# A change to a kernel

A Trainium2 kernel in raw Bass. Each change is traced through the code before it is run; then its result is given, and at the end why.

## The inputs

From the reference program:

~~~python
kernel_name = 'mk_gnn_preln_d4_gnn_r32_c1ab6c'
~~~

The reference program's inputs, by name, type and shape:

~~~text
x: float32 [3125, 128]
src: int32 [103125]
dst: int32 [103125]
edge_type_8: int32 [103125]
L0_gnn_W_root: float32 [128, 128]
L0_gnn_W_rel: float32 [128, 128]
L0_gnn_b_rel: float32 [128]
L0_gnn_gamma: float32 [128]
L0_gnn_beta: float32 [128]
L1_gnn_W_self0: float32 [128, 128]
L1_gnn_W_neigh0: float32 [128, 128]
L1_gnn_b0: float32 [128]
L1_gnn_W_self1: float32 [128, 128]
L1_gnn_W_neigh1: float32 [128, 128]
L1_gnn_b1: float32 [128]
L2_gnn_W_src: float32 [128, 128]
L2_gnn_b_src: float32 [128]
L2_gnn_W_dst: float32 [128, 128]
L2_gnn_b_dst: float32 [128]
L2_gnn_att: float32 [8, 16]
L2_gnn_bias_out: float32 [128]
L2_gnn_ln_gamma: float32 [128]
L2_gnn_ln_beta: float32 [128]
L3_gnn_w1: float32 [8, 128, 128]
L3_gnn_sl1: float32 [128, 128]
L3_gnn_b1: float32 [128]
L3_gnn_w2: float32 [8, 128, 128]
L3_gnn_sl2: float32 [128, 128]
L3_gnn_b2: float32 [128]
~~~

## The kernel

This version passes the check below. Parts that the changes do not touch are left out, as marked.

~~~python
from contextlib import ExitStack
import concourse.bass as bass
from concourse import mybir
F32 = mybir.dt.float32
I32 = mybir.dt.int32
F16 = mybir.dt.float16
B16 = mybir.dt.bfloat16
ALU = mybir.AluOpType
ACT = mybir.ActivationFunctionType
AX = mybir.AxisListType
ENG = mybir.EngineType
P = 128
N = 3125
E = 103125
NT = -(-N // P)
NP = NT * P
LAST = N - (NT - 1) * P
ET = -(-E // P)
U = 13
IT = ET // U
PARTS = ((0, 3), (3, 6), (6, 9), (9, 11), (11, U))
W = 4096 + P
PAIRS = 33
PW = PAIRS * P
PIECES = 2 * ET
PT = U
RING = 3
SEG = 4 * P
R = 8
HEADS = 8
HD = P // HEADS
RW = P + HEADS
# ... lines 33 to 35 left out
BIG = 1e30
# ... lines 37 to 40 left out
HI = NT
WD = 4
CELLS = HI * WD
KT = 7
STEPS_OF = 19
SLOTS = STEPS_OF + 1
EPOCHS = 84
MOMENTS_FROM, VARIANCE_AT, ROOT_AT, SHIFT_AT, RELU_FROM = 16, 42, 44, 48, 54
STEPS = EPOCHS * STEPS_OF
QUARTER = STEPS // 4
GROUP = 4
FEW = 8
WINDOWS = EPOCHS // GROUP
SPANNED = GROUP * STEPS_OF + 1
CHUNK = 112
CHUNKS = 7
DST = CHUNK * WD
# ... lines 58 to 63 stand in the diff
    def __init__(self, eng, sem):
        self.eng, self.sem, self.n = eng, sem, 0
    def after(self, *marks):
        if self.n:
            self.eng.wait_ge(self.sem, self.n)
        for sem, n in marks:
            self.eng.wait_ge(sem, n)
        return self.eng
    def need(self, *marks):
        for sem, n in marks:
            self.eng.wait_ge(sem, n)
        return self.eng
    def did(self, ins):
        ins.then_inc(self.sem, 1)
        self.n += 1
        return (self.sem, self.n)
    def now(self):
        return (self.sem, self.n)
class Dma:
    def __init__(self, sem):
        self.sem, self.n = sem, 0
    def did(self, ins):
        ins.then_inc(self.sem, 16)
        self.n += 16
        return (self.sem, self.n)
    def now(self):
        return (self.sem, self.n)
def build(nc, a, out):
    with ExitStack() as ctx:
        def sem(name):
            return ctx.enter_context(nc.semaphore(name))
        def sb(name, shape, dt=F32):
            return ctx.enter_context(nc.sbuf_tensor(name, shape, dt))
        V = Lane(nc.vector, sem("s_dve"))
        A = Lane(nc.scalar, sem("s_act"))
        T = Lane(nc.tensor, sem("s_pe"))
        G = Lane(nc.gpsimd, sem("s_pool"))
# ... lines 101 to 110 left out
        X = sb("X", [P, NT, P])
        H = sb("H", [P, NT, P])
        trio = sb("trio", [P, 3 * NP])
        HT = trio[:, 0:NP]
        B1T = trio[:, NP:2 * NP]
# ... lines 116 to 124 left out
        pairrow = sb("pairrow", [1, IT + 1, 16], I32)
        pieceidx = sb("piece_column", [P, PT], I32)
# ... lines 127 to 132 left out
        iota_i = sb("iota_i", [P, P], I32)
        iota = sb("iota", [P, P])
        ident = sb("ident", [P, P])
        ones = sb("ones", [P, P])
        zeros = sb("zeros", [P, 512], F16)
# ... lines 138 to 151 left out
        sums = ctx.enter_context(nc.psum_tensor("sums", [P, BANKS * 512], F32))
        pb = [sums[:, i * 512:(i + 1) * 512] for i in range(BANKS)]
        bank = sums[:, :].rearrange("p (j c) -> p j c", c=512)
        def dram(name, shape, dt=F32):
            return nc.dram_tensor(name, shape, dt, kind="Internal").ap()
        adj = dram("adj", [P, (KT * P + SPANNED) * CELLS])
# ... lines 158 to 163 stand in the diff
        s_in = Dma(sem("s_in"))
        s_x = Dma(sem("s_x"))
        s_par = Dma(sem("s_par"))
        mz = V.did(V.after().memset(X[:, NT - 1, :], 0.0))
# ... lines 168 to 170 left out
        d0z = V.did(V.after().memset(d0[:, ET:ET + U + 1], 0))
        V.did(V.after().memset(zeros[:, :], 0.0))
        onz = V.did(V.after().memset(ones[:, :], 1.0))
        dense = ExitStack()
        def tmp(stack, name, shape, dt=F32):
            return stack.enter_context(nc.sbuf_tensor(name, shape, dt))
        ground = ExitStack()
        arena = tmp(ground, "chunk_and_window", [P, CHUNK * CELLS])
        los = tmp(dense, "edge_lo", [P, EPOCHS, STEPS_OF], F16)
# ... lines 180 to 232 stand in the diff
            s_par.did(nc.sync.dma_start(bcol[n][:, :], a[k].rearrange("(d a) -> d a", a=1)))
        s_par.did(nc.sync.dma_start(bfull["L2_att"][:, :],
                                    a["L2_gnn_att"].rearrange("h (a c) -> a (h c)", a=1).to_broadcast([P, P])))
        for dst, k in ((bfull["L1_b0"], "L1_gnn_b0"), (bfull["L1_b1"], "L1_gnn_b1"),
                       (b_sd[:, 0:P], "L2_gnn_b_src"), (b_sd[:, RW:RW + P], "L2_gnn_b_dst"),
# ... lines 238 to 370 stand in the diff
        for j, n in enumerate(raw):
            A.did(nc.scalar.activation(Wt[n][:, :], pb[4][:, j * P:(j + 1) * P], ACT.Copy))
        wt_ready = A.now()
        last_evac = {b: wt_ready for b in (4, 5, 6, 7)}
# ... lines 375 to 443 left out
            return V.did(V.after().scalar_tensor_tensor(out=st["shift"][:, lo:hi], in0=st["sum"][:, lo:hi], scalar=-0.5,
                                                        in1=st["rstd"][:, lo:hi], op0=ALU.mult, op1=ALU.mult))
# ... lines 446 to 449 left out
        def relu_tiles(tiles):
            for t in tiles:
                m = A.did(nc.scalar.activation(H[:, t, :], X[:, t, :], ACT.Relu, bias=st["shift"][:, t:t + 1],
                                               scale=st["rstd"][:, t:t + 1]))
# ... lines 454 to 473 left out
        s_tab = Dma(sem("s_tab"))
# ... lines 475 to 488 left out
        def sum_in_banks(table, index, ready, at_close):
# ... lines 490 to 513 left out
            def add_tiles():
                nc.tensor.wait_ge(*placed)
                place = places(0)
                for i in range(IT):
# ... lines 518 to 528 left out
                    if i < IT - 1:
                        place = places(i + 1)
# ... lines 531 to 558 left out
        def turn_bank(j, src, folded, add):
            T.need(folded[j])
            tiles = tiles_of_bank(j)
            for i, t in enumerate(tiles):
                m = T.did(nc.tensor.transpose(pb[j][:, i * P:(i + 1) * P], src[:, t * P:(t + 1) * P], ident[:, :]))
            last_evac[j] = add(pb[j][:, 0:len(tiles) * P], tiles, m)
            return tiles
# ... lines 566 to 598 stand in the diff
                    first_norm["variance"] = rows_variance(0, NT)
                if e == SHIFT_AT:
# ... lines 601 to 614 stand in the diff
                    nc.tensor.wait_ge(eout_n, e - 1)
                for j in range(4):
                    nc.tensor.matmul(half[:, j * 512:j * 512 + SLOTS // 4 * CELLS], zeros[:, 0:P],
                                     zeros[:, 0:SLOTS // 4 * CELLS], start=True, stop=False)
                nc.tensor.wait_ge(ehot_n, e + 1)
                places = place.pop(e)
                for k in range(STEPS_OF):
                    if e % GROUP == 2 and k == FEW:
                        places = places + places_of(e, FEW, SLOTS)
                    m = nc.tensor.matmul(half[:, bass.ds(places[k], CELLS)], hot_lo[e % 2][:, :, k], hot_cell[e % 2][:, k // 2, :, k % 2],
                                         start=False, stop=False)
# ... lines 626 to 631 stand in the diff
                    nc.tensor.wait_ge(eout_n, e)
                    m = nc.tensor.matmul(half[:, 0:CELLS], ident[:, :],
                                     filled[(e - 1) // GROUP % 2][:, bass.ds(places[STEPS_OF], CELLS)],
                                     start=False, stop=True)
                m.then_inc(ebuilt_n, 1)
                if e + 1 < EPOCHS and e % GROUP == GROUP - 1:
# ... lines 638 to 651 stand in the diff
                for g in range(GROUP):
                    e = w * GROUP + g
                    if e == 1:
                        nc.scalar.wait_ge(*wiped[0])
                    nc.scalar.wait_ge(ebuilt_n, e + 1)
                    if e:
                        nc.scalar.wait_ge(eout_n, e)
                    nc.scalar.activation(
                        filled[w % 2][:, bass.ds(at[g], SLOTS * CELLS)].rearrange("p (a c) -> p a c", a=4),
                        bank[:, (e % 2) * 4:(e % 2) * 4 + 4, 0:SLOTS // 4 * CELLS], ACT.Copy).then_inc(eout_n, 1)
                    if e == ROOT_AT:
# ... lines 663 to 673 stand in the diff
                    nc.sync.wait_ge(s_adj, 16 * w)
                    nc.sync.wait_ge(ebuilt_n, GROUP * w + 1)
                    load_chunk(0, 1)
                nc.sync.wait_ge(eout_n, GROUP * (w + 1))
# ... lines 678 to 692 stand in the diff
        build.close()
        dense.close()
        dense = ExitStack()
        AT = tmp(dense, "sumsT", [P, NP])
        held[0] = tmp(dense, "adj_chunk", [P, CHUNK, HI, WD])
        dsum = B1T[:, NP - DST:NP].rearrange("p (b w) -> p b w", w=WD)
        nc.sync.wait_ge(s_adj, 16 * WINDOWS)
        nc.sync.wait_ge(eout_n, EPOCHS)
        nc.sync.wait_ge(ehot_n, EPOCHS)
        nc.sync.wait_ge(ebuilt_n, EPOCHS)
# ... lines 703 to 750 left out
        drained = aggregate(range(CHUNKS), 1, H, [A.now(), A.now()], keep, degrees)
        load_chunk(0, 0, T.now(), V.now())
        summed = A.now()
        def index_work():
# ... lines 755 to 759 left out
            place, firsts = offrow[0:1, :, 0:U], d0row[0:1, :, 0:U]
# ... lines 761 to 776 left out
            V.did(V.after().tensor_tensor(edge_of["begun"], t, d0[:, 0:ET], ALU.add))
        def places_of(place, firsts):
            V.did(V.after().tensor_scalar(place, firsts, float(STRIDE), None, ALU.is_ge))
            for j in range(2, BANKS):
                V.did(V.after().scalar_tensor_tensor(out=place, in0=firsts, scalar=float(j * STRIDE),
                                                     in1=place, op0=ALU.is_ge, op1=ALU.add))
            V.did(V.after().scalar_tensor_tensor(out=place, in0=place, scalar=float(P),
                                                 in1=firsts, op0=ALU.mult, op1=ALU.add))
            return V.did(V.after().tensor_scalar(place, place, float(BANKS * 512 - P), None, ALU.min))
# ... lines 786 to 794 left out
                count_tiles("begun", 2 * n - 2)
                count_tiles("begun", 2 * n - 1)
        def while_second(n):
            if n == 0:
                count_tiles("begun", 10)
# ... lines 800 to 804 left out
        for c in range(NCH):
# ... lines 806 to 811 left out
            last_evac[b] = A.did(nc.scalar.activation(B1T[:, s], pb[b][:, 0:CH], ACT.Identity,
                                                      bias=bcol["L0_b_rel"][:, 0:1]))
# ... lines 814 to 820 left out
        V.did(V.after().tensor_tensor(bn["scale"][:, :], bn["rstd"][:, :], bcol["L0_gamma"][:, :], ALU.mult))
        V.did(V.after().scalar_tensor_tensor(out=bn["shift"][:, :], in0=mean, scalar=-1.0, in1=bn["scale"][:, :],
                                             op0=ALU.mult, op1=ALU.mult))
        m = V.did(V.after().tensor_tensor(bn["shift"][:, :], bn["shift"][:, :], bcol["L0_beta"][:, :], ALU.add))
# ... lines 825 to 827 left out
        for b, tiles in groups():
            m = A.did(nc.scalar.activation(cols_of(HT, tiles), cols_of(B1T, tiles), ACT.Relu, bias=bn["shift"][:, 0:1],
                                           scale=bn["scale"][:, 0:1]))
# ... lines 831 to 850 left out
        s_one = Dma(sem("s_scale_ones"))
        for lo, n in ((0, P), (P, P), (2 * P, PW * HEADS // P - 2 * P)):
# ... lines 853 to 855 left out
        s_last = Dma(sem("s_tile_last"))
        s_last.did(nc.sync.dma_start(edge_of["ended"].bitcast(I32), a["dst_last"].to_broadcast([P, ET])))
        T.need(h)
        drained = aggregate((6, 0, 1, 2, 3, 4, 5), 1, H, [A.now(), A.now()], keep_mean, after=while_first)
# ... lines 860 to 897 left out
        drained = aggregate((5, 0, 1, 2, 3, 4, 6), 1, H, [A.now(), A.now()], keep_mean, after=second_products)
# ... lines 899 to 915 left out
        both = work[:, 0:NT * 2 * RW].rearrange("p (t d) -> p t d", d=2 * RW)
# ... lines 917 to 919 left out
        scale = rl[:, 1, 0:PAIRS * HEADS].rearrange("p (j h) -> p j h", h=HEADS)
# ... lines 921 to 961 left out
        V.did(V.after().tensor_tensor(pairnode[:, :], paircol[:, :], below["begun"][:, :], ALU.subtract))
# ... lines 963 to 965 left out
        V.did(V.after().tensor_tensor(whole[:, :], below["begun"][:, :], below["ended"][:, :], ALU.subtract))
# ... lines 967 to 969 left out
        V.did(V.after().scalar_tensor_tensor(out=pairrel[:, :], in0=pairrel[:, :], scalar=1.0, in1=whole[:, :],
                                             op0=ALU.add, op1=ALU.mult))
# ... lines 972 to 975 left out
        s_pd = Dma(sem("s_piece_dst"))
# ... lines 977 to 983 left out
        QUART = U * P // 4
        spread = pb[1][:, 0:QUART]
# ... lines 986 to 997 left out
        s_rows = [[sem(f"s_rows{j}_{c}") for c in range(len(PARTS))] for j in range(RING)]
# ... lines 999 to 1001 left out
        s_ends = Dma(sem("s_ends"))
# ... lines 1003 to 1015 left out
        def load_round(r):
# ... lines 1017 to 1029 left out
            nc.sync.dma_start(flags[:, r % 2, :], seg_tile[r * U:(r + 1) * U, :]).then_inc(s_flag[r % 2], 16)
# ... lines 1031 to 1035 left out
        def feed_rounds():
            nc.sync.wait_ge(*s_seg.now())
# ... lines 1038 to 1059 left out
        def turn_alphas(r):
            nc.tensor.wait_ge(alpha_n, r + 1)
            nc.tensor.transpose(pb[4][:, P:P + KH], alpha[:, :], ident[0:KH, 0:KH]).then_inc(bt_n, 1)
# ... lines 1063 to 1074 left out
        def turn_logits(r):
            nc.tensor.wait_ge(lg_n, NPARTS * (r + 1))
            nc.tensor.matmul(pb[4][0:KH, 0:P], line[:, :], ident[:, :], start=True, stop=False)
            nc.tensor.matmul(pb[4][0:KH, 0:P], lgs[:, :], ident[:, :], start=False, stop=True).then_inc(lt_n, 1)
# ... lines 1079 to 1127 left out
        def positive_part(r, c):
# ... lines 1129 to 1135 left out
            nc.scalar.activation(rl[:, c, 0:(hi - lo) * P].rearrange("p (k d) -> p k d", d=P), ev[:, :, 0:P],
                                 ACT.Relu, scale=0.8).then_inc(rl_n, 1)
        def put_sums(r, c, at):
# ... lines 1139 to 1141 left out
            for k in range(lo, hi):
                if r or k:
                    nc.scalar.wait_ge(out_n, r * U + k)
                nc.scalar.activation(pairs[:, bass.ds(at[k], P)], pb[6 + q % 2][:, (k - lo) * P:(k - lo + 1) * P],
                                     ACT.Copy).then_inc(out_n, 1)
        def move_rounds():
# ... lines 1148 to 1150 left out
            for r in range(IT + 1):
                if r:
                    at = nc.values_load_multi_w_load_instructions(
                        pairrow[0:1, r - 1, 0:U], engines=(ENG.Activation,), min_val=0, max_val=PW - P,
                        skip_runtime_bounds_check_because="made on the chip from the tiles' first nodes")[1]
                if r < IT:
                    nc.scalar.wait_ge(flag_n, r + 1)
                    nc.scalar.activation(firsts[:, :], pb[5][0:KH, 0:P], ACT.Copy).then_inc(first_n, 1)
# ... lines 1159 to 1179 left out
        def turned_hots(r, j):
# ... lines 1181 to 1183 left out
            nc.vector.tensor_scalar(hotT[r % 2][:, j * QUART:(j + 1) * QUART], spread, paircol[:, 0:1], None,
                                    ALU.is_equal).then_inc(hotT_n, 1)
# ... lines 1186 to 1494 left out
    src, dst, typ = (np.ascontiguousarray(inputs[n]) for n in ("src", "dst", "edge_type_8"))
    src = np.concatenate([src, np.zeros(pad, src.dtype)])
# ... lines 1497 to 1521 left out
~~~

## The check

Each version is built for the chip and then run in the instruction-level simulator with its race detector on. The run must end, and the outputs must be finite and agree with the reference within bounds. A version can fail by a data race, a semaphore race, a deadlock, NaN or inf, wrong values, a read of memory that it has not written, or a refusal by the build. The simulator fills memory that was never written with NaN and refuses most reads of bytes that still belong to an earlier tile. The race detector takes semaphore waits and drains, with what follows from them, as order. Queue order serves between TensorE's matmuls and transposes, except in the row-tile case below; on another engine it does not order a compute instruction's write after an earlier compute instruction's read, whatever the distance. It also counts as data races, when nothing orders them, two engines on one PSUM bank and 32-partition quadrant, reads included; two matmuls from different row tiles of one tiling mode into one bank and quadrant; and two Pool instructions in which different Q7 cores both read or both write the same 16 partitions, the cores being counted from each operand's start partition. A wait on an engine's compute instruction covers its earlier compute instructions. Most reads of SBUF or PSUM bytes last written under another tensor's name are refused, padding included.

## Change 1, to the kernel above

~~~diff
--- before.py
+++ after.py
@@ -58,6 +58,11 @@
 BLOCKS = CHUNK * CHUNKS
 assert (WINDOWS - 1) * GROUP * STEPS_OF - (ET - 1) >= CHUNK and RELU_FROM + NT <= EPOCHS
 assert EPOCHS % GROUP == 0 and STEPS % 4 == 0 and STEPS >= ET + BLOCKS - 1 and KT * P >= BLOCKS
+BEGUN = ((0, 4), (0, KT), (0, KT), (0, KT))
+HELD = ((0, 4), (0, KT), (0, KT), (3, KT))
+SIGNED = 4
+MIDDLE = N // 2
+assert QUARTER <= 4 * P and 3 * QUARTER - (BLOCKS - 1) >= 3 * P and BLOCKS * WD - (BLOCKS - 1) > N - ET and MIDDLE < 1567
 assert BLOCKS * WD >= N and SLOTS % 4 == 0 and SLOTS // 4 * CELLS <= 512
 assert PIECES <= PT * P and N + ET + P - 1 <= PW and ET % U == 0 and ET * P >= E and CH * 4 <= 2048
 class Lane:
@@ -158,6 +163,7 @@
         xs_t, xd_t = dram("xs_t", [NP, RW]), dram("xd_t", [W, RW])
         rel_t = [dram(f"rel_table{j}", [R * NP, P]) for j in (0, 1)]
         rel_tile = dram("rel_tile", [KT * P, P], F16)
+        step_row = dram("step_row", [1, STEPS + 1 + EPOCHS], F16)
         seg_tile = dram("seg_tile", [KT * P, SEG])
         piece_t = dram("piece_t", [HEADS, ET, 4])
         scale_t = dram("scale_t", [PW, HEADS])
@@ -180,53 +186,139 @@
         cells = tmp(dense, "edge_cell", [P, EPOCHS, SLOTS], F16)
         iota_lo = tmp(dense, "iota_lo", [P, P, STEPS_OF], F16)
         iota_cell = tmp(dense, "iota_cell", [P, CELLS, 2], F16)
-        steprow = tmp(dense, "steprow", [1, EPOCHS, 32], I32)
+        steprow = tmp(dense, "steprow", [EPOCHS, 32], I32)
         dstf = invdeg[:, 4 * P:(4 + KT) * P].rearrange("p (k e) -> p k e", e=P)
         relf = invdeg[:, (4 + KT) * P:(4 + 2 * KT) * P].bitcast(F16)[:, 0:KT * P].rearrange("p (k e) -> p k e", e=P)
         twice = invdeg[:, (4 + 2 * KT) * P:(4 + 3 * KT) * P].rearrange("p (k e) -> p k e", e=P)
-        seg = HT[:, 0:KT * 3 * P].rearrange("p (k a e) -> p k a e", k=KT, a=3)
+        seg = H[:, :, :].rearrange("p t d -> p (t d)")[:, 0:KT * 3 * P].rearrange("p (k a e) -> p k a e", k=KT, a=3)
         epochrow = tmp(dense, "epochrow", [1, WINDOWS, 16], I32)
         windowrow = tmp(dense, "windowrow", [1, WINDOWS], I32)
         early = ExitStack()
         srow = arena[:, 0:KT * P].bitcast(I32).rearrange("p (k e) -> p k e", e=P)
         lower = arena[:, KT * P:KT * P + KT * ET // 2].bitcast(B16)
-        past = arena[:, 3720:3720 + KT * STEPS // 2].bitcast(B16).rearrange("p (k s) -> p k s", s=STEPS)
+        past = arena[:, 3720:3720 + KT * STEPS // 2].bitcast(F16).rearrange("p (k s) -> p k s", s=STEPS)
         iota_si = arena[:, 3720 + KT * STEPS // 2:3720 + KT * STEPS // 2 + STEPS].bitcast(I32)
         drow = tmp(early, "dst_rows", [P, KT, P], I32)
         dlast = tmp(early, "dst_last", [P, ET], I32)
-        hi_i = tmp(early, "hi_i", [P, 2, KT, P], I32)
-        digits = tmp(early, "digits", [P, 4, KT, P], B16)
+        hi_i = tmp(early, "hi_i", [P, KT, P], I32)
+        digits = tmp(early, "digits", [P, 3, KT, P], F16)
         at_tile = past
-        ones16 = tmp(early, "ones16", [P, P], B16)
+        ones16 = tmp(early, "ones16", [P, P], F16)
         iota_s = tmp(early, "iota_s", [P, STEPS], F16)
         ts = tmp(early, "step_tile", [P, STEPS], F16)
         iota_ci = tmp(early, "iota_ci", [P, CELLS], I32)
+        centre = tmp(early, "centre", [P, 1])
         pid_i = tmp(early, "pid_i", [P, KT], I32)
         pid = tmp(early, "pid", [P, KT])
+        minus_pid = tmp(early, "minus_pid", [P, KT])
         first_d = tmp(early, "block_first", [P, KT])
+        before_d = tmp(early, "block_before", [P, SIGNED])
         starts = tmp(early, "block_starts", [P, KT])
-        bs = B1T[:, 0:STEPS]
-        rels = iota_si[:, :].bitcast(F32)
-        inside = lower[:, 0:2 * STEPS].bitcast(F32)
+        bs = tmp(early, "step_block", [2, STEPS + 1 + EPOCHS], F16)
+        offsets = tmp(early, "offsets", [2, 2])
+        offset_rows = tmp(early, "offset_rows", [2, 2, P], F16)
+        far = iota_si[:, :].bitcast(F32)
         b0 = tmp(early, "epoch_block", [1, EPOCHS])
-        nc.sync.wait_ge(*d0z)
-        s_tabin, s_dlast = Dma(sem("s_tabin")), Dma(sem("s_dst_last"))
+        joint = tmp(early, "epoch_steps", [EPOCHS, SLOTS], F16)
+        jr, turns = tmp(early, "step_slot", [EPOCHS, STEPS_OF]), tmp(early, "slot_bank", [EPOCHS, STEPS_OF])
+        s_tabin, s_dlast, s_raw = Dma(sem("s_tabin")), Dma(sem("s_dst_last")), Dma(sem("s_raw_weights"))
+        s_rowed, s_joint = Dma(sem("s_step_rows")), Dma(sem("s_epoch_firsts"))
         s_dlast.did(nc.sync.dma_start(dlast[:, :], a["dst_last"].to_broadcast([P, ET])))
         s_tabin.did(nc.sync.dma_start(srow[:, :, :], a["src_rows"]))
         s_tabin.did(nc.sync.dma_start(drow[:, :, :], a["dst_rows"]))
         s_tabin.did(nc.sync.dma_start(twice.bitcast(I32), a["next_rows"]))
-        nc.sync.wait_ge(*mz)
-        s_x.did(nc.sync.dma_start(X[:, 0:NT - 1, :], a["x"][0:(NT - 1) * P, :].rearrange("(t p) d -> p t d", p=P)))
-        s_x.did(nc.sync.dma_start(X[0:LAST, NT - 1, :], a["x"][(NT - 1) * P:N, :]))
         raw = {"L1_s0": a["L1_gnn_W_self0"], "L1_n0": a["L1_gnn_W_neigh0"],
                "L1_s1": a["L1_gnn_W_self1"], "L1_n1": a["L1_gnn_W_neigh1"]}
         wraw = {n: invdeg[:, j * P:(j + 1) * P] for j, n in enumerate(raw)}
         for n, src in raw.items():
-            s_par.did(nc.sync.dma_start(wraw[n], src))
+            s_raw.did(nc.sync.dma_start(wraw[n], src))
+        nc.sync.wait_ge(*mz)
+        s_x.did(nc.sync.dma_start(X[:, 0:NT - 1, :], a["x"][0:(NT - 1) * P, :].rearrange("(t p) d -> p t d", p=P)))
+        s_x.did(nc.sync.dma_start(X[0:LAST, NT - 1, :], a["x"][(NT - 1) * P:N, :]))
         for dst, k in ((Wt["L0_rel"], "L0_gnn_W_rel"), (Wt["L0_root"], "L0_gnn_W_root"),
                        (w_sd[:, 0:P], "L2_gnn_W_src"), (w_sd[:, RW:RW + P], "L2_gnn_W_dst"),
                        (Wt["L3_sl1"], "L3_gnn_sl1"), (Wt["L3_sl2"], "L3_gnn_sl2")):
             s_par.did(nc.sync.dma_start(dst[:, :], a[k]))
+        pio = G.did(G.after().iota(pid_i[:, :], pattern=[[P, KT]], base=0, channel_multiplier=1))
+        sio = G.did(G.after().iota(iota_si[:, :], pattern=[[1, STEPS]], base=0, channel_multiplier=0))
+        io = G.did(G.after().iota(iota_i[:, :], pattern=[[1, P]], base=0, channel_multiplier=0))
+        cio = G.did(G.after().iota(iota_ci[:, :], pattern=[[1, CELLS]], base=1, channel_multiplier=0))
+        G.did(G.after().memset(ident[:, :], 0.0))
+        idn = G.did(G.after().affine_select(out=ident[:, :], in_=ident[:, :], compare_op=ALU.not_equal, fill=1.0,
+                                            base=0, pattern=[[-1, P]], channel_multiplier=1))
+        paired = G.did(G.after().iota(pairrow[:, :, :], pattern=[[U, IT + 1], [1, 16]], base=0, channel_multiplier=0))
+        G.did(G.after().iota(pieceidx[:, :], pattern=[[P, PT]], base=0, channel_multiplier=1))
+        def quarter(j):
+            return slice(j * QUARTER, (j + 1) * QUARTER)
+        V.did(V.after().memset(cells[:, :, STEPS_OF:SLOTS], 0.0))
+        V.did(V.after(pio).tensor_copy(pid[:, :], pid_i[:, :]))
+        V.did(V.after().tensor_scalar(first_d[:, :], pid[:, :], float(WD), None, ALU.mult))
+        bef = V.did(V.after().tensor_scalar(before_d[:, :], first_d[:, KT - SIGNED:KT], -0.5, None, ALU.add))
+        V.did(V.after().tensor_scalar(minus_pid[:, :], pid[:, :], -1.0, None, ALU.mult))
+        for j in (0, 1):
+            V.did(V.after().tensor_scalar(offsets[:, j:j + 1], pid[0:2, 0:1], float(MIDDLE + 2 * WD + j), -float(WD),
+                                          ALU.mult, ALU.add))
+            V.did(V.after().tensor_scalar(offset_rows[:, j, :], ones[0:2, :], offsets[:, j:j + 1], None, ALU.mult))
+        V.did(V.after().memset(ones16[:, :], 1.0))
+        V.did(V.after().memset(centre[:, :], -(WD - 1) / 2.0))
+        blocked = V.did(V.after().memset(bs[:, :], 1.0))
+        ios = A.did(A.after(sio).activation(iota_s[:, :], iota_si[:, :], ACT.Copy))
+        A.did(A.after(io).activation(iota[:, :], iota_i[:, :], ACT.Copy))
+        A.did(A.after(cio).activation(iota_cell[:, :, :], iota_ci[:, :].unsqueeze(2).to_broadcast([P, CELLS, 2]), ACT.Copy))
+        A.need(s_dlast.now(), bef)
+        for g in range(SIGNED):
+            at = (KT - SIGNED + g) * ET
+            signed = A.did(nc.scalar.activation(lower[:, at:at + ET], dlast[:, :], ACT.Sign, bias=before_d[:, g:g + 1],
+                                                scale=-1.0, accum_out=starts[:, KT - SIGNED + g:KT - SIGNED + g + 1]))
+        A.need(s_tabin.now())
+        centred = A.did(nc.scalar.activation(digits[:, 1], drow[:, :, :], ACT.Copy, bias=-float(MIDDLE)))
+        A.did(nc.scalar.activation(dstf[:, :, :], drow[:, :, :], ACT.Copy))
+        copied = A.did(nc.scalar.activation(twice, twice.bitcast(I32), ACT.Copy))
+        V.after(s_dlast.now())
+        for g in range(KT - SIGNED):
+            V.did(nc.vector.tensor_scalar(lower[:, g * ET:(g + 1) * ET], dlast[:, :], first_d[:, g:g + 1], 0.0,
+                                          ALU.is_lt, ALU.add, accum_out=starts[:, g:g + 1]))
+        V.did(V.need(s_tabin.now()).tensor_scalar(hi_i[:, :, :], srow[:, :, :], 7, None, ALU.arith_shift_right))
+        last = starts[:, KT - SIGNED:KT]
+        V.did(V.after(signed).tensor_scalar(last, last, float(ET), 0.5, ALU.add, ALU.mult))
+        begun = V.did(V.after().scalar_tensor_tensor(out=starts[:, :], in0=starts[:, :], scalar=float(ET - 1), in1=pid[:, :],
+                                                     op0=ALU.min, op1=ALU.add))
+        T.need(begun)
+        for _ in range(4):
+            nc.tensor.matmul(pb[7][:, :], zeros[:, 0:P], zeros[:, :], start=True, stop=True)
+        V.after(ios)
+        passed = []
+        for half in (0, 2):
+            for g in range(KT):
+                lo, hi = (half + (half == 0 and g >= BEGUN[0][1])) * QUARTER, (half + 2) * QUARTER
+                m = V.did(nc.vector.tensor_scalar(past[:, g, lo:hi], iota_s[:, lo:hi], starts[:, g:g + 1], None, ALU.is_ge))
+            passed.append(m)
+        counted = []
+        for j, (lo, hi) in enumerate(BEGUN):
+            T.need(passed[j // 2])
+            for g in range(lo, hi):
+                m = nc.tensor.matmul(pb[j][:, 0:QUARTER], ones16[:, :], past[:, g, quarter(j)],
+                                     start=(g == lo), stop=(g == hi - 1))
+            counted.append(T.did(m))
+        A.did(A.after().activation(iota_lo[:, :, :], iota[:, :].unsqueeze(2).to_broadcast([P, P, STEPS_OF]), ACT.Copy))
+        A.need(blocked)
+        bsd = []
+        for j in range(4):
+            A.need(counted[j])
+            bsd.append(A.did(nc.scalar.activation(bs[0:1, quarter(j)], pb[j][0:1, 0:QUARTER], ACT.Copy)))
+        A.did(nc.scalar.activation(bs[0:1, STEPS:STEPS + 1], pb[0][0:1, 0:1], ACT.Copy))
+        based = A.did(A.after().activation(
+            bs[0:1, STEPS + 1:STEPS + 1 + EPOCHS].rearrange("p (w g) -> p w g", g=GROUP),
+            bs[0:1, 0:STEPS].rearrange("p (w k) -> p w k", k=GROUP * STEPS_OF)[:, :, 0:1].to_broadcast([1, WINDOWS, GROUP]),
+            ACT.Copy))
+        nc.sync.wait_ge(*based)
+        steps_of = bs[0:1, 0:STEPS].rearrange("p (e k) -> p e k", k=STEPS_OF)
+        s_rowed.did(nc.sync.dma_start(step_row[0:1, :], bs[0:1, :]))
+        nc.sync.wait_ge(*s_rowed.now())
+        s_joint.did(nc.sync.dma_start(joint[:, 0:STEPS_OF],
+                                      step_row[0:1, 0:STEPS].rearrange("a (e k) -> (a e) k", k=STEPS_OF)))
+        s_joint.did(nc.sync.dma_start(joint[:, STEPS_OF:SLOTS],
+                                      step_row[0:1, STEPS:STEPS + EPOCHS].rearrange("a (e k) -> (a e) k", k=1)))
         s_par.did(nc.sync.dma_start(wrel[:, :, :], a["L3_gnn_w1"].rearrange("r d e -> d r e")))
         for n, k in (("L0_b_rel", "L0_gnn_b_rel"), ("L0_gamma", "L0_gnn_gamma"), ("L0_beta", "L0_gnn_beta"),
                      ("L3_b1", "L3_gnn_b1"), ("L3_b2", "L3_gnn_b2")):
@@ -238,133 +330,92 @@
                        (bfull["L2_bias_out"], "L2_gnn_bias_out"), (bfull["L2_ln_gamma"], "L2_gnn_ln_gamma"),
                        (bfull["L2_ln_beta"], "L2_gnn_ln_beta")):
             s_par.did(nc.sync.dma_start(dst[:, :], a[k].rearrange("(a d) -> a d", a=1).to_broadcast([P, P])))
+        nc.sync.wait_ge(*d0z)
         s_in.did(nc.sync.dma_start(srcs[:, 0:ET], a["src_col"]))
         s_in.did(nc.sync.dma_start(relidx[:, 0:ET], a["type_col"]))
         s_in.did(nc.sync.dma_start(rel[:, 0:ET].bitcast(I32), a["dst_col"]))
         s_in.did(nc.sync.dma_start(d0[:, 0:ET], a["dst_first"].to_broadcast([P, ET])))
         s_in.did(nc.sync.dma_start(pieced[:, :], a["piece_col"]))
-        pio = G.did(G.after().iota(pid_i[:, :], pattern=[[P, KT]], base=0, channel_multiplier=1))
-        sio = G.did(G.after().iota(iota_si[:, :], pattern=[[1, STEPS]], base=0, channel_multiplier=0))
-        io = G.did(G.after().iota(iota_i[:, :], pattern=[[1, P]], base=0, channel_multiplier=0))
-        cio = G.did(G.after().iota(iota_ci[:, :], pattern=[[1, CELLS]], base=1, channel_multiplier=0))
-        G.did(G.after().memset(ident[:, :], 0.0))
-        idn = G.did(G.after().affine_select(out=ident[:, :], in_=ident[:, :], compare_op=ALU.not_equal, fill=1.0,
-                                            base=0, pattern=[[-1, P]], channel_multiplier=1))
-        paired = G.did(G.after().iota(pairrow[:, :, :], pattern=[[U, IT + 1], [1, 16]], base=0, channel_multiplier=0))
-        G.did(G.after().iota(pieceidx[:, :], pattern=[[P, PT]], base=0, channel_multiplier=1))
-        ios = A.did(A.after(sio).activation(iota_s[:, :], iota_si[:, :], ACT.Copy))
-        iof = A.did(A.after(io).activation(iota[:, :], iota_i[:, :], ACT.Copy))
-        A.did(A.after(cio).activation(iota_cell[:, :, :], iota_ci[:, :].unsqueeze(2).to_broadcast([P, CELLS, 2]), ACT.Copy))
-        A.did(A.after().activation(iota_lo[:, :, :], iota[:, :].unsqueeze(2).to_broadcast([P, P, STEPS_OF]), ACT.Copy))
-        V.did(V.after().memset(cells[:, :, STEPS_OF:SLOTS], 0.0))
-        V.did(V.after(pio).tensor_copy(pid[:, :], pid_i[:, :]))
-        V.did(V.after().tensor_scalar(first_d[:, :], pid[:, :], float(WD), None, ALU.mult))
-        V.did(V.after().memset(ones16[:, :], 1.0))
-        V.after(s_dlast.now())
-        for g in range(KT):
-            m = V.did(nc.vector.tensor_scalar(lower[:, g * ET:(g + 1) * ET], dlast[:, :], first_d[:, g:g + 1], 0.0,
-                                              ALU.is_lt, ALU.add, accum_out=starts[:, g:g + 1]))
-        V.did(V.after().scalar_tensor_tensor(out=starts[:, :], in0=starts[:, :], scalar=float(ET - 1), in1=pid[:, :],
-                                             op0=ALU.min, op1=ALU.add))
-        V.after(ios)
-        for g in range(KT):
-            m = V.did(nc.vector.tensor_scalar(past[:, g, :], iota_s[:, :], starts[:, g:g + 1], None, ALU.is_ge))
-        T.need(m)
+        def tiles_of_steps(j):
+            lo, hi = HELD[j]
+            V.did(V.need(counted[j]).scalar_tensor_tensor(out=ts[:, quarter(j)], in0=pb[j][:, 0:QUARTER], scalar=-1.0,
+                                                          in1=iota_s[:, quarter(j)], op0=ALU.add, op1=ALU.subtract))
+            V.after()
+            for k in range(lo, hi):
+                m = V.did(nc.vector.tensor_scalar(at_tile[:, k, quarter(j)], ts[:, quarter(j)], minus_pid[:, k:k + 1], None,
+                                                  ALU.is_equal))
+            return m
+        found = [tiles_of_steps(0)]
+        both = V.did(V.after(centred).scalar_tensor_tensor(out=digits[:, 2], in0=hi_i[:, :, :], scalar=float(WD),
+                                                           in1=digits[:, 1], op0=ALU.mult, op1=ALU.add))
+        within = V.did(nc.vector.scalar_tensor_tensor(out=digits[:, 0], in0=hi_i[:, :, :], scalar=-float(P),
+                                                      in1=srow[:, :, :], op0=ALU.mult, op1=ALU.add))
+        found += [tiles_of_steps(j) for j in (1, 2, 3)]
+        def look(b, j, plane, offset=None):
+            lo, hi = HELD[j]
+            for k in range(lo, hi):
+                m = nc.tensor.matmul(pb[b][:, 0:QUARTER], digits[:, plane, k, :], at_tile[:, k, quarter(j)],
+                                     start=(k == lo), stop=(k == hi - 1 and offset is None))
+            if offset is not None:
+                m = nc.tensor.matmul(pb[b][:, 0:QUARTER], offset_rows[:, offset, :], bs[:, quarter(j)], start=False, stop=True)
+            return T.did(m)
+        def cells_of_quarter(j):
+            return V.did(V.need(spread[j], placed_c[j]).scalar_tensor_tensor(
+                out=cells[:, 21 * j:21 * j + 21, 0:STEPS_OF], in0=far[:, quarter(j)].rearrange("p (e k) -> p e k", k=STEPS_OF),
+                scalar=WD * WD / 4.0, in1=pb[j][:, 0:QUARTER].rearrange("p (e k) -> p e k", k=STEPS_OF),
+                op0=ALU.is_lt, op1=ALU.mult))
+        ehot_n, estep_n, ebuilt_n, eout_n = sem("s_epoch_hots"), sem("s_epoch_steps"), sem("s_epoch_built"), sem("s_epoch_out")
+        LO, CELL = P * STEPS_OF // 2, SLOTS * CELLS // 2
+        hot_lo = [t[:, 0:LO].bitcast(F16).rearrange("p (l k) -> p l k", k=STEPS_OF) for t in (B1T, HT)]
+        hot_cell = [t[:, LO:LO + CELL].bitcast(F16).rearrange("p (g c k) -> p g c k", c=CELLS, k=2) for t in (B1T, HT)]
+        def compare_epoch(e):
+            nc.vector.tensor_tensor(hot_lo[e % 2][:, :, :], iota_lo[:, :, :],
+                                    los[:, e, :].unsqueeze(1).to_broadcast([P, P, STEPS_OF]), ALU.is_equal)
+            couples = cells[:, e, :].rearrange("p (g k) -> p g k", k=2)
+            nc.vector.tensor_tensor(hot_cell[e % 2][:, :, :, :],
+                                    iota_cell[:, :, :].unsqueeze(1).to_broadcast([P, SLOTS // 2, CELLS, 2]),
+                                    couples.unsqueeze(2).to_broadcast([P, SLOTS // 2, CELLS, 2]),
+                                    ALU.is_equal).then_inc(ehot_n, 1)
+        placed_d, placed_c, spread, lod, celled = [], [], [], [], []
         for j in range(4):
-            for g in range(KT):
-                counted = nc.tensor.matmul(pb[j][:, 0:QUARTER], ones16[:, :], past[:, g, j * QUARTER:(j + 1) * QUARTER],
-                                           start=(g == 0), stop=(g == KT - 1))
-        counted = T.did(counted)
-        def quarters(t):
-            return t.rearrange("p (j c) -> p j c", c=QUARTER)
-        V.did(V.after(s_tabin.now()).tensor_scalar(hi_i[:, 0], srow[:, :, :], 7, None, ALU.arith_shift_right))
-        hs = V.did(V.after().tensor_scalar(hi_i[:, 1], drow[:, :, :], 7, None, ALU.arith_shift_right))
-        A.did(A.after(hs).activation(digits[:, 1], hi_i[:, 0], ACT.Copy))
-        A.did(A.after().activation(digits[:, 3], hi_i[:, 1], ACT.Copy, scale=float(P)))
-        V.did(V.after().scalar_tensor_tensor(out=digits[:, 0], in0=hi_i[:, 0], scalar=-float(P), in1=srow[:, :, :],
-                                             op0=ALU.mult, op1=ALU.add))
-        dg = V.did(V.after().scalar_tensor_tensor(out=digits[:, 2], in0=hi_i[:, 1], scalar=-float(P), in1=drow[:, :, :],
-                                                  op0=ALU.mult, op1=ALU.add))
-        V.did(V.after(counted).tensor_scalar(quarters(bs[:, :]), bank[:, 0:4, 0:QUARTER], -1.0, None, ALU.add))
-        bsd = V.now()
-        V.did(V.after().tensor_tensor(ts[:, :], iota_s[:, :], bs[:, :], ALU.subtract))
-        V.after()
-        for k in range(KT):
-            m = V.did(nc.vector.tensor_scalar(at_tile[:, k, :], ts[:, :], pid[:, k:k + 1], None, ALU.is_equal))
-        G.need(s_tabin.now(), m)
-        G.did(G.after().tensor_copy(twice, twice.bitcast(I32)))
-        G.did(G.after().tensor_copy(dstf[:, :, :], drow[:, :, :]))
-        G.did(G.after().memset(seg[:, :, 1, 0:1], 1.0))
-        G.did(G.after().tensor_tensor(seg[:, :, 1, 1:P], dstf[:, :, 1:P], dstf[:, :, 0:P - 1], ALU.subtract))
-        G.did(G.after().tensor_scalar(seg[:, :, 0, :], seg[:, :, 1, :], 1.0, -BIG, ALU.min, ALU.mult))
-        G.did(G.after().tensor_scalar(seg[:, :, 1, :], seg[:, :, 1, :], 1.0, -1.0, ALU.min, ALU.mult))
-        G.did(G.after().tensor_scalar(seg[:, :, 2, :], seg[:, :, 1, :], 1.0, None, ALU.add))
-        G.did(G.after().memset(seg[:, :, 1, P - 1:P], -BIG))
-        G.did(G.after().tensor_copy(seg[:, :, 1, 0:P - 1], seg[:, :, 0, 1:P]))
-        G.did(G.after().tensor_tensor(twice, twice, dstf, ALU.subtract))
-        G.did(G.after().tensor_scalar(twice, twice, 1.0, 1.0, ALU.min, ALU.add))
-        relled = G.did(G.after().tensor_tensor(relf, dstf[:, :, :],
-                                               dstf[:, :, 0:1].to_broadcast([P, KT, P]), ALU.subtract))
-        s_seg = Dma(sem("s_segments"))
-        nc.sync.wait_ge(*relled)
-        s_seg.did(nc.sync.dma_start(rel_tile.rearrange("(k p) e -> p k e", p=P), relf))
-        s_seg.did(nc.sync.dma_start(seg_tile[:, 3 * P:SEG].rearrange("(k p) s -> p k s", p=P), twice))
-        s_seg.did(nc.sync.dma_start(seg_tile[:, 0:3 * P].rearrange("(k p) s -> p k s", p=P),
-                                    seg[:, :, :, :].rearrange("p k a e -> p k (a e)")))
-        T.need(m, A.now(), dg)
-        for b, terms in ((4, (0,)), (0, (1,))):
-            for j in range(4):
-                for k in range(KT):
-                    m = nc.tensor.matmul(pb[b + j][:, 0:QUARTER], digits[:, terms[0], k, :],
-                                         at_tile[:, k, j * QUARTER:(j + 1) * QUARTER],
-                                         start=(k == 0), stop=(k == KT - 1))
-            looked = T.did(m)
-            if b == 4:
-                lod = A.did(A.after(looked).activation(los[:, :, :].rearrange("p e k -> p (e k)")
-                                                       .rearrange("p (j c) -> p j c", c=QUARTER),
-                                                       bank[:, 4:8, 0:QUARTER], ACT.Copy))
-        T.need(lod)
-        for j in range(4):
-            for k in range(KT):
+            T.need(found[j], centred)
+            if j > 1:
+                T.need(lod[j - 2], spread[j - 2])
+            placed_d.append(look(4 + j, j, 1, 0))
+            T.need(both, bsd[j])
+            placed_c.append(look(j, j, 2, 1))
+            T.need(within)
+            if j > 1:
+                T.need(celled[j - 2])
+            looked = look((6, 7, 4, 5)[j], j, 0)
+            A.need(placed_d[j])
+            spread.append(A.did(nc.scalar.activation(far[:, quarter(j)], pb[4 + j][:, 0:QUARTER], ACT.Square,
+                                                     bias=centre[:, 0:1])))
+            A.need(looked)
+            lod.append(A.did(nc.scalar.activation(los[:, 21 * j:21 * j + 21, :].rearrange("p e k -> p (e k)"),
+                                                  pb[(6, 7, 4, 5)[j]][:, 0:QUARTER], ACT.Copy)))
+            celled.append(cells_of_quarter(j))
+            if j == 1:
+                V.after(lod[0])
+                compare_epoch(0)
+                V.need(s_joint.now())
+                V.did(nc.vector.tensor_scalar(jr[:, :], joint[:, 0:STEPS_OF], joint[:, 0:1], None, ALU.subtract))
+                V.did(nc.vector.tensor_scalar(steprow[:, STEPS_OF:SLOTS], joint[:, 0:1], joint[:, STEPS_OF:SLOTS],
+                                              float(CELLS), ALU.subtract, ALU.mult))
+                V.did(V.after().tensor_scalar(turns[:, :], jr[:, :], float(SLOTS // 4), None, ALU.is_ge))
                 for q in (2, 3):
-                    m = nc.tensor.matmul(pb[4 + j][:, 0:QUARTER], digits[:, q, k, :],
-                                         at_tile[:, k, j * QUARTER:(j + 1) * QUARTER],
-                                         start=(k == 0 and q == 2), stop=(k == KT - 1 and q == 3))
-        dsts = T.did(m)
-        def by_epoch(t):
-            return t.rearrange("p (e k) -> p e k", k=STEPS_OF)
-        bs0 = bs[0:1, :].rearrange("p (e k) -> p e k", k=STEPS_OF)
-        jr = rels[0:1, :].rearrange("p (e k) -> p e k", k=STEPS_OF)
-        step = steprow[0:1, :, 0:STEPS_OF]
-        V.did(V.after().tensor_copy(b0[:, :], bs0[:, :, 0]))
-        V.did(V.after().tensor_tensor(jr, bs0, b0[:, :].unsqueeze(2).to_broadcast([1, EPOCHS, STEPS_OF]), ALU.subtract))
-        V.did(V.after().tensor_scalar(step, jr, float(SLOTS // 4), None, ALU.is_ge))
-        for q in (2, 3):
-            V.did(V.after().scalar_tensor_tensor(out=step, in0=jr, scalar=float(q * SLOTS // 4), in1=step,
-                                                 op0=ALU.is_ge, op1=ALU.add))
-        V.did(V.after().tensor_scalar(jr, jr, float(CELLS), None, ALU.mult))
-        V.did(V.after().scalar_tensor_tensor(out=step, in0=step, scalar=float(512 - SLOTS // 4 * CELLS), in1=jr,
-                                             op0=ALU.mult, op1=ALU.add))
-        b0w = b0[:, :].rearrange("p (w g) -> p w g", g=GROUP)
-        V.did(V.after().tensor_scalar(b0[:, :], b0[:, :], float(CELLS), None, ALU.mult))
-        V.did(V.after().tensor_copy(windowrow[:, :], b0w[:, :, 0]))
-        V.did(V.after().tensor_tensor(epochrow[0:1, :, 0:GROUP], b0w,
-                                      b0w[:, :, 0:1].to_broadcast([1, WINDOWS, GROUP]), ALU.subtract))
-        carry = steprow[0:1, :, STEPS_OF:STEPS_OF + 1].rearrange("p (w g) k -> p w (g k)", g=GROUP)
-        V.did(V.after().tensor_copy(carry[:, :, 1:GROUP], epochrow[0:1, :, 1:GROUP]))
-        V.did(V.after().memset(carry[:, 0:1, 0:1], 0))
-        stepped = V.did(V.after().tensor_tensor(carry[:, 1:WINDOWS, 0], b0w[:, 1:WINDOWS, 0], b0w[:, 0:WINDOWS - 1, 0],
-                                                ALU.subtract))
-        V.did(V.after(dsts).scalar_tensor_tensor(out=quarters(rels), in0=quarters(bs[:, :]), scalar=-float(WD),
-                                                 in1=bank[:, 4:8, 0:QUARTER], op0=ALU.mult, op1=ALU.add))
-        V.did(V.after().tensor_scalar(inside, rels, 0.0, None, ALU.is_ge))
-        V.did(V.after().scalar_tensor_tensor(out=inside, in0=rels, scalar=float(WD), in1=inside,
-                                             op0=ALU.is_lt, op1=ALU.mult))
-        V.did(V.after(looked).scalar_tensor_tensor(out=quarters(rels), in0=bank[:, 0:4, 0:QUARTER], scalar=float(WD),
-                                                   in1=quarters(rels), op0=ALU.mult, op1=ALU.add))
-        celled = V.did(V.after().scalar_tensor_tensor(out=cells[:, :, 0:STEPS_OF], in0=by_epoch(rels),
-                                                      scalar=1.0, in1=by_epoch(inside), op0=ALU.add, op1=ALU.mult))
-        T.need(idn, s_par.now(), celled)
+                    V.did(V.after().scalar_tensor_tensor(out=turns[:, :], in0=jr[:, :], scalar=float(q * SLOTS // 4),
+                                                         in1=turns[:, :], op0=ALU.is_ge, op1=ALU.add))
+                V.did(V.after().tensor_scalar(jr[:, :], jr[:, :], float(CELLS), None, ALU.mult))
+                stepped = V.did(V.after().scalar_tensor_tensor(
+                    out=steprow[:, 0:STEPS_OF], in0=turns[:, :], scalar=float(512 - SLOTS // 4 * CELLS), in1=jr[:, :],
+                    op0=ALU.mult, op1=ALU.add))
+                b0w = b0[:, :].rearrange("p (w g) -> p w g", g=GROUP)
+                V.did(nc.vector.tensor_scalar(b0[:, :], steps_of[:, :, 0], -1.0, float(CELLS), ALU.add, ALU.mult))
+                V.did(V.after().tensor_copy(windowrow[:, :], b0w[:, :, 0]))
+                windowed = V.did(V.after().tensor_tensor(epochrow[0:1, :, 0:GROUP], b0w,
+                                                         b0w[:, :, 0:1].to_broadcast([1, WINDOWS, GROUP]), ALU.subtract))
+        T.need(idn, s_raw.now(), lod[2])
         for j, n in enumerate(raw):
             tw = T.did(nc.tensor.transpose(pb[4][:, j * P:(j + 1) * P], wraw[n], ident[:, :]))
         A.need(tw)
@@ -566,33 +617,34 @@
         early.close()
         build = ExitStack()
         filled = [tmp(build, "adj_window", [P, SPANNED * CELLS]), arena[:, 0:SPANNED * CELLS]]
-        LO, CELL = P * STEPS_OF // 2, SLOTS * CELLS // 2
-        hot_lo = [t[:, 0:LO].bitcast(F16).rearrange("p (l k) -> p l k", k=STEPS_OF) for t in (B1T, HT)]
-        hot_cell = [t[:, LO:LO + CELL].bitcast(F16).rearrange("p (g c k) -> p g c k", c=CELLS, k=2) for t in (B1T, HT)]
         G.need(V.now(), T.now(), A.now())
         wiped = [G.did(nc.gpsimd.memset(filled[j][:, SLOTS * CELLS * (1 - j):], 0.0)) for j in (0, 1)]
-        ehot_n, estep_n, ebuilt_n, eout_n = sem("s_epoch_hots"), sem("s_epoch_steps"), sem("s_epoch_built"), sem("s_epoch_out")
+        G.need(copied)
+        G.did(G.after().memset(seg[:, :, 1, 0:1], 1.0))
+        G.did(G.after().tensor_tensor(seg[:, :, 1, 1:P], dstf[:, :, 1:P], dstf[:, :, 0:P - 1], ALU.subtract))
+        G.did(G.after().tensor_scalar(seg[:, :, 0, :], seg[:, :, 1, :], 1.0, -BIG, ALU.min, ALU.mult))
+        G.did(G.after().tensor_scalar(seg[:, :, 1, :], seg[:, :, 1, :], 1.0, -1.0, ALU.min, ALU.mult))
+        G.did(G.after().tensor_scalar(seg[:, :, 2, :], seg[:, :, 1, :], 1.0, None, ALU.add))
+        G.did(G.after().memset(seg[:, :, 1, P - 1:P], -BIG))
+        G.did(G.after().tensor_copy(seg[:, :, 1, 0:P - 1], seg[:, :, 0, 1:P]))
+        G.did(G.after().tensor_tensor(twice, twice, dstf, ALU.subtract))
+        G.did(G.after().tensor_scalar(twice, twice, 1.0, 1.0, ALU.min, ALU.add))
+        relled = G.did(G.after().tensor_tensor(relf, dstf[:, :, :],
+                                               dstf[:, :, 0:1].to_broadcast([P, KT, P]), ALU.subtract))
+        s_seg = Dma(sem("s_segments"))
         s_adj = sem("s_adj_stored")
         root_n = sem("s_first_root")
         s_held = [Dma(sem("s_chunk0")), Dma(sem("s_chunk1"))]
         held = [None, arena[:, :].rearrange("p (b h w) -> p b h w", h=HI, w=WD)]
         first_norm = {}
         def compare_epochs():
-            V.after()
-            for e in range(EPOCHS):
-                if e == 1:
-                    V.need(s_seg.now())
+            V.after(lod[3])
+            for e in range(1, EPOCHS):
                 if e == MOMENTS_FROM:
                     V.need(s_x.now())
                 if e > 1:
                     nc.vector.wait_ge(estep_n, e - 1)
-                nc.vector.tensor_tensor(hot_lo[e % 2][:, :, :], iota_lo[:, :, :],
-                                        los[:, e, :].unsqueeze(1).to_broadcast([P, P, STEPS_OF]), ALU.is_equal)
-                couples = cells[:, e, :].rearrange("p (g k) -> p g k", k=2)
-                nc.vector.tensor_tensor(hot_cell[e % 2][:, :, :, :],
-                                        iota_cell[:, :, :].unsqueeze(1).to_broadcast([P, SLOTS // 2, CELLS, 2]),
-                                        couples.unsqueeze(2).to_broadcast([P, SLOTS // 2, CELLS, 2]),
-                                        ALU.is_equal).then_inc(ehot_n, 1)
+                compare_epoch(e)
                 if MOMENTS_FROM <= e < MOMENTS_FROM + NT:
                     tile_moments(X, [e - MOMENTS_FROM])
                 if e == VARIANCE_AT:
@@ -601,14 +653,14 @@
                     first_norm["shift"] = rows_shift(0, NT, (root_n, 1))
         def places_of(e, lo, hi):
             place = nc.values_load_multi_w_load_instructions(
-                steprow[0:1, e, lo:hi], engines=(ENG.PE,), min_val=0, max_val=(SPANNED - 1) * CELLS,
+                steprow[e:e + 1, lo:hi], engines=(ENG.PE,), min_val=0, max_val=(SPANNED - 1) * CELLS,
                 skip_runtime_bounds_check_because="made on the chip from counts")[1]
             return [nc.s_assert_within(v, 0, 2048 - CELLS, skip_runtime_bounds_check_because="made on the chip")
                     for v in place[:STEPS_OF - lo]] + list(place[STEPS_OF - lo:])
         def count_edges():
-            T.need(stepped, A.now())
-            place = {n: places_of(n, 0, SLOTS) for n in (0, 1)}
-            place[2] = places_of(2, 0, FEW)
+            T.need(stepped)
+            place = {0: places_of(0, 0, SLOTS)}
+            T.need(celled[3], A.now())
             for e in range(EPOCHS):
                 half = sums[:, (e % 2) * 2048:(e % 2 + 1) * 2048]
                 if e > 1:
@@ -626,6 +678,8 @@
                 m.then_inc(estep_n, 1)
                 for j in range(1 if e else 0, 4):
                     m = nc.tensor.matmul(half[:, j * 512:j * 512 + 1], zeros[:, 0:P], zeros[:, 0:1], start=False, stop=True)
+                if e == 0:
+                    place.update({1: places_of(1, 0, SLOTS), 2: places_of(2, 0, FEW)})
                 if e % GROUP == 2:
                     place[e + 1] = places_of(e + 1, 0, SLOTS)
                 if e:
@@ -638,14 +692,12 @@
                     place.update((n, places_of(n, 0, SLOTS)) for n in (e + 1, e + 2))
                     place[e + 3] = places_of(e + 3, 0, FEW)
         def move_out():
-            A.need(stepped)
+            A.need(windowed, celled[3])
             for w in range(WINDOWS):
                 at = nc.values_load_multi_w_load_instructions(
                     epochrow[0:1, w, 0:GROUP], engines=(ENG.Activation,), min_val=0,
                     max_val=(SPANNED - SLOTS) * CELLS, skip_runtime_bounds_check_because="made on the chip from counts")[1]
-                if w == 0:
-                    nc.scalar.wait_ge(*relled)
-                elif w == 1:
+                if w == 1:
                     nc.scalar.wait_ge(*wiped[1])
                 elif w:
                     nc.scalar.wait_ge(s_adj, 16 * (w - 1))
@@ -663,11 +715,11 @@
                         A.need(first_norm["variance"])
                         nc.scalar.activation(st["sd"][:, :], st["var"][:, :], ACT.Sqrt).then_inc(root_n, 1)
                     if e == RELU_FROM:
-                        A.need(first_norm["shift"])
+                        A.need(first_norm["shift"], s_seg.now())
                     if RELU_FROM <= e < RELU_FROM + NT:
                         first_norm["rows"] = relu_tiles([e - RELU_FROM])
         def store_windows():
-            nc.sync.wait_ge(*stepped)
+            nc.sync.wait_ge(*windowed)
             for w in range(WINDOWS):
                 first = nc.sync.value_load(windowrow[0:1, w:w + 1], min_val=0, max_val=KT * P * CELLS)
                 if w == WINDOWS - 1:
@@ -678,15 +730,21 @@
                 if w:
                     nc.sync.wait_ge(s_adj, 16 * w)
                 nc.sync.dma_start(adj[:, bass.ds(first, SPANNED * CELLS)], filled[w % 2][:, :]).then_inc(s_adj, 16)
+                if w == 3:
+                    nc.sync.wait_ge(*relled)
+                    s_seg.did(nc.sync.dma_start(rel_tile.rearrange("(k p) e -> p k e", p=P), relf))
+                    s_seg.did(nc.sync.dma_start(seg_tile[:, 3 * P:SEG].rearrange("(k p) s -> p k s", p=P), twice))
+                    s_seg.did(nc.sync.dma_start(seg_tile[:, 0:3 * P].rearrange("(k p) s -> p k s", p=P),
+                                                seg[:, :, :, :].rearrange("p k a e -> p k (a e)")))
         def load_chunk(c, b, *marks):
             for mark in marks:
                 nc.sync.wait_ge(*mark)
             s_held[b].did(nc.sync.dma_start(held[b][:, :, :, :].rearrange("p b h w -> p (b h w)"),
                                             adj[:, c * CHUNK * CELLS:(c + 1) * CHUNK * CELLS]))
+        store_windows()
         compare_epochs()
         count_edges()
         move_out()
-        store_windows()
         T.need((ebuilt_n, EPOCHS), (eout_n, EPOCHS))
         A.need((eout_n, EPOCHS))
         V.need((estep_n, EPOCHS), (eout_n, EPOCHS))
~~~

### Trace

**Step 1. Hunks in order.**
- Constants: BEGUN, HELD, SIGNED=4, MIDDLE=1562, with new asserts.
- New DRAM `step_row` [1, STEPS+1+EPOCHS] F16.
- Setup: `steprow` becomes [EPOCHS, 32], `seg` moves from HT to H, and `digits` has three F16 planes. `bs` is a [2, 1681] F16 tile. `far` aliases `iota_si`. The new tiles are `offsets`, `offset_rows`, `joint`, `jr`, `turns`, `centre` and `before_d`. The raw weights get the semaphore `s_raw`.
- Block counts: four column groups move to ScalarE by Sign. Counting is split per quarter on banks 0 to 3, and ScalarE copies row 0 of each bank into `bs`. A trip through DRAM then fills `joint`.
- Lookups: per quarter on banks 4 to 7, 0 to 3 and 6, 7, 4, 5, with a K=2 offset matmul reading `bs`.
- Epoch 0 compare moves earlier. The segment work on Pool and its DMAs move later. `count_edges` and `move_out` wait on other marks. `store_windows` is called first.

**Step 2. Block ranges.** ET=806, STEPS=1596, QUARTER=399, BLOCKS=784. Is it sound to skip groups? A start is min(count, 805)+pid, which is at least pid, so steps below 399 concern only pids below 399. Groups 0 to 3 cover them, as `BEGUN[0]` and `HELD[0]` say. In quarter 3 the tile is step−b, at least 1197−783=414, so starting at k=3 (384) loses nothing. Near the end pids 784 and up begin at 1589, giving tile 805, which is still held. The arithmetic agrees.

**Step 3. Sign counts.** `bias=before_d`, `scale=-1.0` give sign(first−0.5−dlast), so the sum is 2·count−806. `last, float(ET), 0.5, ALU.add, ALU.mult` restores the count. VectorE waits `V.after(signed)`, and the last Sign mark covers the earlier ones. Columns 0 to 2 of `starts` come from VectorE and 3 to 6 from ScalarE, so none is unwritten.

**Step 4. Offset arithmetic.** `offsets` is −4 on partition 0 and 1566+j on partition 1. With `bs` row 0 = count and row 1 = 1, the sum is −4(count−1)+1562+j. Added to dst−1562 it yields dst−4b, and for plane 2 it yields dst−4b+4·hi+1. The square of (rel−1.5) is below 4 exactly for rel 0 to 3. The largest F16 constant is 1567, which is exact. The values match those of the removed code, provided that `bs` is complete when read.

**Step 5. Who orders `bs` before the first offset matmul?** The writer is ScalarE:
`A.need(counted[j])`, then `bsd.append(A.did(nc.scalar.activation(bs[0:1, quarter(j)], pb[j][0:1, 0:QUARTER], ACT.Copy)))`.
The first reader on TensorE is at j=0: `T.need(found[j], centred)`, then `placed_d.append(look(4 + j, j, 1, 0))`, whose last matmul takes `bs[:, quarter(j)]`. Only the following line says `T.need(both, bsd[j])`.

Does `found[0]` imply `bsd[0]`? It is the mark of `tiles_of_steps(0)`, which begins `V.need(counted[j])`. VectorE's earlier waits on ScalarE are `signed` and `ios`, both issued on ScalarE before the `bs` copies. `centred` is also issued before them. So nothing carries `bsd[0]` to TensorE. On ScalarE the 2432-column `iota_lo` copy even stands between `counted` and `bsd[0]`. The bytes hold the memset 1.0 if read early, so this is an unordered write and read, not unwritten memory.

At j=1 TensorE has waited on `bsd[0]` but not `bsd[1]`. At j=2, `T.need(lod[j - 2], spread[j - 2])` waits on ScalarE marks issued after all four `bsd` copies, so quarters 2 and 3 are ordered.

**Step 6. Banks 0 to 3 during the copies.** Two readers follow `counted[j]`. ScalarE reads `pb[j][0:1, 0:QUARTER]` for `bs`, and VectorE reads `in0=pb[j][:, 0:QUARTER]` in `tiles_of_steps(j)`. Is one ordered after the other? VectorE needs `counted[j]` only, and ScalarE needs `counted[j]` only. Before `found[0]` no VectorE wait names a `bsd` mark, and ScalarE waits on no `found` mark before its copies. `V.after(centred)` before quarters 1 to 3 is too early a mark to help.

Both touch partitions 0 to 31 of bank j. The Trainium skill's PSUM page states that two engines on one bank and quadrant collide, ScalarE reading with VectorE reading included. The check counts this as a data race. The extra copy `pb[0][0:1, 0:1]` into `bs[0:1, STEPS:STEPS + 1]` meets the same bank. This holds for all four quarters.

**Step 7. Reuse of banks.** Bank j is rewritten by `placed_c`, after `both`, `bsd[j]` and `found[j]`, so both readers of step 6 are finished there. Looked banks 6, 7 at j=0, 1 have only the bank-7 warm-up matmuls before them, on the same engine. At j=2 `placed_d` rewrites bank 6, after `lod[0]` and `spread[0]`. Looked bank 4 at j=2 waits `celled[0]`, which itself waited `spread[0]`. These close.

**Step 8. Carry row.** `bs[STEPS]` equals the first count, and the 84 entries after it are window bases. `joint[e, 19]` reads `step_row[STEPS+e]`: for e=0 the first count, giving 0, and for e≥1 the base of epoch e−1's window. Epoch 4 gets b0[4]−b0[0], and epoch 1 gets b0[1]−b0[0], as in the removed `carry`. The DMA pair is ordered by `nc.sync.wait_ge(*s_rowed.now())`, and VectorE waits `s_joint.now()`.

**Step 9. Arena and H.** `past` spans 3720 to 9306 and `iota_si`/`far` 9306 to 10902, of 11200. The first write to `far` follows `placed_d[0]`, itself after VectorE's `V.after(ios)`, so the old read is finished. Pool's wipes wait on V, T and A. `seg` in H is stored by `s_seg`, and the first H write waits `A.need(first_norm["shift"], s_seg.now())`; since `store_windows()` is now called first, that value counts the three DMAs.

**Step 10. Build and liveness.** The bf16-to-F16 changes keep matmul operands 16-bit. The [EPOCHS, 1] F16 pointer scalars are legal by the VectorE page. SP stores windows in order against `eout_n`, and `relled` depends only on Pool work that needs no SP action. No cycle appears.

**Step 11. Weighing.** Two unordered pairs stand on every schedule: ScalarE and VectorE reading banks 0 to 3 after the same `counted[j]`, and TensorE reading `bs` for quarters 0 and 1 ahead of the wait on `bsd[j]`. The bank pair is met first. Wrong values could follow from the second, but the race detector is expected to report a data race before any output is compared.

Verdict before the run: it fails with a data race (chance of passing: 4 in 100).

### Result

The version failed with a data race.

~~~text
PsumBankConflict: PSUM bank conflict (core 0): Activation READ(sums) and the earlier DVE READ(sums) both use PSUM bank 0, partitions 0-31, and nothing orders them: the earlier instruction is DVE instruction #40 and engine Activation is only synchronized with DVE instructions through #32.
Prior Instruction I-243 : DVE TensorScalarPtr wait:S[s_pe]>=1 out=[dt.float16@step_tile_set:[[1596, 128], [1, 399]]] in=[dt.float32@sums_set:[[4096, 128], [1, 399]], -1, dt.float16@iota_s_set:[[1596, 128], [1, 399]]] op0=AluOpType.add reverse0=False op1=AluOpType.subtract reverse1=False apply_transpose=False is_tensor_scalar_addr=False is_scalar_tensor_tensor=True is_tensor_tensor_scan=False negate_second_output=False  update:S[s_dve]++1
Current Instruction I-207 : ACT Activation wait:S[s_pe]>=1 out=[dt.float16@step_block_set:[[1681, 1], [1, 399]]] in=[dt.float32@sums_set:[[4096, 1], [1, 399]], 0, 1, 0] func=ActivationFunctionType.Copy  update:S[s_act]++1
~~~

## Trying a fix

Step 6 found this. DVE #40, prior I-243, is the `ts` instruction reading bank 0; I-207 is the ScalarE copy into `bs`. Both wait only for s_pe>=1, and #32 is too early. Step 5's `bs` read and the `pb[0]` re-read need order too; the dropped `s_par` wait likely does.

~~~diff
--- before.py
+++ after.py
@@ -307,5 +307,5 @@
             A.need(counted[j])
             bsd.append(A.did(nc.scalar.activation(bs[0:1, quarter(j)], pb[j][0:1, 0:QUARTER], ACT.Copy)))
-        A.did(nc.scalar.activation(bs[0:1, STEPS:STEPS + 1], pb[0][0:1, 0:1], ACT.Copy))
+        A.did(A.after().activation(bs[0:1, STEPS:STEPS + 1], bs[0:1, 0:1], ACT.Copy))
         based = A.did(A.after().activation(
             bs[0:1, STEPS + 1:STEPS + 1 + EPOCHS].rearrange("p (w g) -> p w g", g=GROUP),
@@ -339,5 +339,5 @@
         def tiles_of_steps(j):
             lo, hi = HELD[j]
-            V.did(V.need(counted[j]).scalar_tensor_tensor(out=ts[:, quarter(j)], in0=pb[j][:, 0:QUARTER], scalar=-1.0,
+            V.did(V.need(counted[j], bsd[j]).scalar_tensor_tensor(out=ts[:, quarter(j)], in0=pb[j][:, 0:QUARTER], scalar=-1.0,
                                                           in1=iota_s[:, quarter(j)], op0=ALU.add, op1=ALU.subtract))
             V.after()
@@ -379,5 +379,5 @@
         placed_d, placed_c, spread, lod, celled = [], [], [], [], []
         for j in range(4):
-            T.need(found[j], centred)
+            T.need(found[j], centred, bsd[j])
             if j > 1:
                 T.need(lod[j - 2], spread[j - 2])
@@ -746,5 +746,5 @@
         count_edges()
         move_out()
-        T.need((ebuilt_n, EPOCHS), (eout_n, EPOCHS))
+        T.need((ebuilt_n, EPOCHS), (eout_n, EPOCHS), s_par.now())
         A.need((eout_n, EPOCHS))
         V.need((estep_n, EPOCHS), (eout_n, EPOCHS))
~~~

VectorE reads each count bank only after ScalarE's copy, and the carry value now comes from `bs`, so no later ScalarE read meets bank 0. TensorE waits for the `bs` quarter before its offset matmul. ScalarE's copies need only the counts and the earlier memset, so no cycle arises. The parameter wait returns before the later products. The remaining risk is a race or a wrong value that the first stop hid, perhaps in lines left out. Chance of passing: 66 in 100.

The patched version passed the check.

The run confirms that the patched order passes; it was not run on a chip. The patch cures the fault and gives up the overlap of the two bank reads. "No later ScalarE read meets bank 0" is false: `move_out` reads it on even epochs. `counted[j]` in the patched VectorE wait and `bsd[j]` in both `T.need` lines are redundant. The `s_par` wait guessed at left-out lines; no run shows that it is needed.

## Why change 1 failed

The deciding rule is on the Trainium skill's PSUM page and in the check: two engines on one bank and quadrant must be ordered, reads included. Before the change VectorE alone read the counts, through `bank[:, 0:4, 0:QUARTER]` after `counted`. The page measured wrong data for such colliding reads, so on a chip the collision error is to be expected, and wrong data may follow, wherever these reads overlap in time; whether they do was not run.

The trace in hindsight. Step 6 decided it with the reported pair. Step 1's list of new tiles leaves out `minus_pid`, which decides nothing. Step 7 is false: "both readers of step 6 are finished there" leaves out `pb[0][0:1, 0:1]`, read after `bsd[3]`, while `placed_c[0]` rewrites bank 0 after `bsd[0]` and `found[0]`, which do not cover it. Step 10 is false: "`relled` depends only on Pool work that needs no SP action" omits `G.need(V.now(), T.now(), A.now())` and `G.need(copied)`, which lead back to DMAs issued earlier on SP; no cycle follows. Step 5's fault is real by the code, though the message does not name it. The patched version lacks it.

To carry over. When a change gives a PSUM bank and quadrant a second reading engine, check that waits, direct or through other marks, order the two reads, since a wait of each on the producer does not. Check too that every later small read there is covered before TensorE rewrites it.
